# A change to a kernel

A Trainium2 kernel in raw Bass. Each change is traced through the code before it is run; then its result is given, and at the end why.

## The inputs

From the reference program:

~~~python
kernel_name = 'mk_dlrm_tower_d1_rec_r8_df1f7a'
~~~

The reference program's inputs, by name, type and shape:

~~~text
r_dense_t: float32 [2048, 256]
ids: int32 [2048, 26]
tbl_0: float32 [12500, 64]
tbl_1: float32 [1250, 64]
tbl_2: float32 [125000, 64]
tbl_3: float32 [1250, 64]
tbl_4: float32 [1000, 64]
tbl_5: float32 [12500, 64]
tbl_6: float32 [1000, 64]
tbl_7: float32 [12500, 64]
tbl_8: float32 [125000, 64]
tbl_9: float32 [1000, 64]
tbl_10: float32 [1250, 64]
tbl_11: float32 [1000, 64]
tbl_12: float32 [1250, 64]
tbl_13: float32 [1000, 64]
tbl_14: float32 [1000, 64]
tbl_15: float32 [12500, 64]
tbl_16: float32 [125000, 64]
tbl_17: float32 [12500, 64]
tbl_18: float32 [12500, 64]
tbl_19: float32 [1000, 64]
tbl_20: float32 [1000, 64]
tbl_21: float32 [12500, 64]
tbl_22: float32 [1000, 64]
tbl_23: float32 [1000, 64]
tbl_24: float32 [1000, 64]
tbl_25: float32 [12500, 64]
W_top1: float32 [768, 512]
b_top1: float32 [512]
W_top2: float32 [512, 256]
b_top2: float32 [256]
W_top3: float32 [256, 1]
L0_rec_Wd: float32 [128, 256]
L0_rec_gd: float32 [128]
L0_rec_bd: float32 [128]
L0_rec_Ws: float32 [128, 64]
L0_rec_gs: float32 [128]
L0_rec_bs: float32 [128]
L0_rec_Wsi: float32 [32, 26]
L0_rec_gsi: float32 [32]
L0_rec_bsi: float32 [32]
L0_rec_Wl: float32 [512, 528]
L0_rec_gl: float32 [512]
L0_rec_bl: float32 [512]
~~~

## The kernel

This version passes the check below. Parts that the changes do not touch are left out, as marked.

~~~python
import numpy as np
import concourse.bass as bass
from concourse import mybir
from contextlib import ExitStack
VOCABS = [12500, 1250, 125000, 1250, 1000, 12500, 1000, 12500, 125000, 1000, 1250, 1000, 1250,
          1000, 1000, 12500, 125000, 12500, 12500, 1000, 1000, 12500, 1000, 1000, 1000, 12500]
B, NS, D, E, P, KD = 2048, 26, 64, 128, 32, 256
OUT_LN, DIMS, H1, H2 = 512, 384, 512, 256
TB = 128
NT = B // TB
J = 4
G = TB // J
CH = 4
GC = G // CH
JN = J * NS
JP = J * P
W34 = P + 2
TW = J * W34
NPAIR = NS // 2
EPS = 1e-5
N_EXT = P + 2
K4 = N_EXT + P // 2
# ... lines 23 to 31 left out
def build(nc, ids, tables, dT, WdT, gd, bd, Ws, gs, bs, WsiT, gsi, bsi, WlT, glc, blc,
# ... lines 33 to 37 left out
    X = mybir.AxisListType.X
    ctx = ExitStack()
    with ctx:
        def sb(name, shape, dt=fp32):
            return ctx.enter_context(nc.sbuf_tensor(name, shape, dt))
# ... lines 43 to 46 left out
        ident = sb("ident", [128, 128])
        ones = sb("ones", [128, 128])
        avg = sb("avg", [128, 128])
        eps = sb("eps", [128, 2])
# ... lines 51 to 55 left out
        lhs0 = sb("lhs0", [128, E])
        lhs1 = sb("lhs1", [128, E])
        wsi4 = sb("wsi4", [JN, P])
        wsisum = sb("wsisum", [JN, 1])
        mixw = sb("mixw", [JN, J, P])
# ... lines 61 to 75 left out
        w1 = sb("w1", [128, 5, H1])
        w2 = sb("w2", [128, 4, H2])
        w3 = sb("w3", [128, 2])
        b1 = sb("b1", [128, 4])
        b2 = sb("b2", [128, 2])
        dt_all = sb("dt_all", [128, 2, B])
# ... lines 82 to 84 left out
        xrstd = sb("xrstd", [TB, NT])
        xr = sb("xr", [TB, 2, 4, E])
        x_all = sb("x_all", [E, B])
        sx_all = sb("sx_all", [TB, NT])
        idx_all = sb("idx_all", [TB, NT, NS], i32)
        idx = [sb(f"idx{v}", [TB, NS], i32) for v in range(2)]
        e_sb = [sb(f"e_sb{v}", [TB, NS * D]) for v in range(2)]
        eT = sb("eT", [128, NPAIR, TB])
        ege = sb("ege", [TB, NS, D])
# ... lines 94 to 100 stand in the diff
        sq = sb("sq", [E, 2, 512])
        ssq = sb("ssq", [E, 2, 16])
        sd2 = sb("sd2", [E, 2, 16])
        rstd2 = sb("rstd2", [E, 2, 16])
        T = sb("T", [E, G, TW])
        zs = [sb(f"zs{v}", [JP, G, W34]) for v in range(2)]
        zb = [sb(f"zb{v}", [TB, P, W34]) for v in range(2)]
        cz = sb("cz", [TB, 5 * 128])
        xt = sb("xt", [128, 5, TB])
# ... lines 110 to 114 left out
        hT = sb("hT", [128, 3, 2, TB])
        h1T = sb("h1T", [128, 4, 2 * TB])
        h2T = sb("h2T", [128, 2, 2 * TB])
        y_sb = sb("y_sb", [1, B])
        pA = ps("pA", [128, 2, 512])
        pM = ps("pM", [128, 512])
        pY = ps("pY", [128, 2, 512])
        pZ = ps("pZ", [128, 4, 256])
        pW = ps("pW", [128, 512])
# ... lines 124 to 131 left out
        late_dve = sem("late_dve")
# ... lines 133 to 143 left out
        sp_step = sem("sp_step")
# ... lines 145 to 147 left out
        gathered = [sem(f"gathered{v}") for v in range(2)]
# ... lines 149 to 151 left out
        ege_ready = sem("ege_ready")
        var1_ready = sem("var1_ready")
        sd1_ready = sem("sd1_ready")
        scaled = sem("scaled")
        es_stored = [sem(f"es_stored{v}") for v in range(2)]
        en_loaded = [sem(f"en_loaded{v}") for v in range(2)]
        mix_full = sem("mix_full")
        m_ready = sem("m_ready")
        y_full = sem("y_full")
# ... lines 161 to 164 left out
        t_ready = sem("t_ready")
        xcol_ready = sem("xcol_ready")
        z_full = sem("z_full")
# ... lines 168 to 170 left out
        zb_loaded = [sem(f"zb_loaded{v}") for v in range(2)]
        cz_dve = sem("cz_dve")
        cz_act = sem("cz_act")
        pair_full = sem("pair_full")
        xt_ready = sem("xt_ready")
# ... lines 176 to 181 left out
        hT_ready = sem("hT_ready")
        h1_full = sem("h1_full")
        h1_ready = sem("h1_ready")
        h2_full = sem("h2_full")
        h2_ready = sem("h2_ready")
        top_full = sem("top_full")
        y_ready = sem("y_ready")
        y_stored = sem("y_stored")
# ... lines 190 to 209 stand in the diff
            return bass.AP(tensor=base.tensor, offset=base.offset + size * W34, ap=[base.ap[0]] + free)
        early_dmas = [
            (ws[:, :], Ws), (vecs[:, 2:3], gs), (lhs0[D:D + 1, :], bs), (lhs1[0:1, :], bs),
            (wsi4[0:NS, :], WsiT), (wsi4[NS:2 * NS, :], WsiT), (wsi4[2 * NS:3 * NS, :], WsiT),
            (wsi4[3 * NS:4 * NS, :], WsiT),
        ]
        dense_dmas = [(wd[:, :, :], WdT.rearrange("(k p) e -> p k e", p=128)), (vecs[:, 0:1], gd), (vecs[:, 1:2], bd)]
        late_dmas = [
# ... lines 218 to 222 left out
            (w1[:, 0:3, :], W1[0:DIMS, :].rearrange("(k p) m -> p k m", p=128)),
            (w1[:, 3:5, :], W1[OUT_LN:OUT_LN + KD, :].rearrange("(k p) m -> p k m", p=128)),
            (w2[:, :, :], W2.rearrange("(k p) m -> p k m", p=128)),
            (w3[:, :], W3c), (b1[:, :], b1c), (b2[:, :], b2c),
        ]
        W_EARLY, W_DENSE, W_LATE = (16 * len(dmas) for dmas in (early_dmas, dense_dmas, late_dmas))
        XC = B // 512
        def x_bank(c):
            return (pY if c < 2 else pA)[:, c % 2, :]
        def xt_bank(c):
            return pW if c % 2 else pM
        @block.sync
        def _(sp):
            sp.dma_start(idx_all[:, :, :], ids.rearrange("(t p) n -> p t n", p=TB)).then_inc(ids_in, 16)
            sp.wait_ge(consts_ready, 1)
            for dst, src in early_dmas:
                sp.dma_start(dst, src).then_inc(w_early, 16)
            for dst, src in dense_dmas:
                sp.dma_start(dst, src).then_inc(w_dense, 16)
            for h in range(2):
                half = slice(B // 2 * h, B // 2 * (h + 1))
                sp.dma_start(dt_all[:, :, half], dT[:, half].rearrange("(k p) b -> p k b", p=128))\
                    .then_inc(dt_in[h], 16)
            for dst, src in late_dmas:
                sp.dma_start(dst, src).then_inc(w_late, 16)
            def tile(i, u):
                t = 2 * i + u
                v = 1 - u
                if exists(t - 1):
                    sp.wait_ge(zs_act, 32 * t)
                    sp.wait_ge(zs_dve, 32 * t)
                    sp.sem_inc(sp_step, 1)
                    sp.dma_start(z_dram[bass.ds(t - 1, 1)].rearrange("o g j p q -> (o j p) g q"),
                                 zs[v][:, :, :]).then_inc(zs_stored[v], 16)
                    sp.wait_ge(zs_stored[v], 16 * (i + u))
                    sp.sem_inc(sp_step, 1)
                    if later(t - 2):
                        sp.wait_ge(cz_dve, 7 * (t - 2))
                        sp.sem_inc(sp_step, 1)
                        sp.wait_ge(cz_act, 2 * (t - 2))
                    sp.sem_inc(sp_step, 1)
                    sp.dma_start(zb[v][:, :, :],
# ... lines 265 to 275 stand in the diff
                    sp.sem_inc(sp_step, 1)
                    sp.dma_start(en_sb[v][:, :, :],
                                 e_dram[bass.ds(t + 1, 1)].rearrange("o (g k) d -> (o k) g d", k=JN))\
                      .then_inc(en_loaded[v], 16)
            tiles(sp, tile)
            sp.wait_ge(y_ready, NT // 2)
            sp.dma_start(y_out.rearrange("b o -> o b"), y_sb[:, :]).then_inc(y_stored, 16)
            sp.wait_ge(y_stored, 16)
        @block.gpsimd
        def _(pool):
            nc.gpsimd.memset(ident[:, :], 0.0).then_inc(prep_pool, 1)
# ... lines 287 to 290 left out
            nc.gpsimd.affine_select(out=blockmask[:, :], in_=blockmask[:, :], compare_op=ALU.is_ge, fill=0.0,
                                    base=0, pattern=[[-NS, J]], channel_multiplier=1).then_inc(prep_pool, 1)
            pool.wait_ge(prep_pool, 4)
            nc.gpsimd.affine_select(out=blockmask[:, :], in_=blockmask[:, :], compare_op=ALU.is_ge, fill=0.0,
                                    base=NS - 1, pattern=[[NS, J]], channel_multiplier=-1).then_inc(prep_pool, 1)
            pool.wait_ge(ids_in, 16)
            def gather(i, v):
                t = 2 * i + v
                if later(16 * NS * i):
                    pool.wait_ge(gathered[v], 16 * NS * i)
# ... lines 301 to 308 stand in the diff
                        out=e_sb[v][:, n * D:(n + 1) * D], out_offset=None, in_=tables[n],
                        in_offset=bass.IndirectOffsetOnAxis(ap=idx[v][:, n:n + 1], axis=0))\
                        .then_inc(gathered[v], 16)
            gather(0, 0)
            gather(0, 1)
            with pool.Fori(1, NT // 2) as i:
# ... lines 315 to 317 left out
        def _(pe):
            mm = nc.tensor.matmul
# ... lines 320 to 322 left out
            mm(pW[:, 0:D], avg[:, :], ws[:, :], start=True, stop=True).then_inc(prep_pe, 1)
# ... lines 324 to 332 left out
            for c in range(XC + 2):
                if c < XC:
                    pe.wait_ge(dt_in[2 * c // XC], 16)
                    for a in range(4):
                        t = 4 * c + a
                        for k in range(2):
                            last = mm(x_bank(c)[:, E * a:E * (a + 1)], dt_all[:, k, TB * t:TB * (t + 1)], wd[:, k, :],
                                      start=(k == 0), stop=(k == 1))
                    last.then_inc(x_raw, 1)
                if c >= 2:
# ... lines 343 to 349 left out
                    last.then_inc(x_tr, 1)
            def late():
                pe.wait_ge(w_late, W_LATE)
                pe.wait_ge(late_dve, 1)
                pe.wait_ge(x_out, XC)
                for k in range(5):
                    for h in range(2):
                        last = mm(pM[:, 4 * k + 2 * h:4 * k + 2 * h + 2], selT_sb[:, h, 128 * k:128 * (k + 1)],
                                  gb[:, :], start=True, stop=True)
                last.then_inc(late_pe, 1)
                for t in range(NT):
                    last = mm(pW[:, t:t + 1], x_all[:, TB * t:TB * (t + 1)], ones[:, 0:1], start=True, stop=True)
                last.then_inc(late_pe, 1)
                pe.wait_ge(late_dve, 2)
                for k in range(5):
                    rows = 128 if k < 4 else K4
                    last = mm(pZ[0:K4, 0:2, :], dext[0:rows, k, :], wl[0:rows, k, :], start=(k == 0), stop=(k == 4))
                last.then_inc(late_pe, 1)
            def tile(i, u):
# ... lines 369 to 371 left out
                def z_fill(c, f):
                    tz, c1 = (t, c - 1) if c else (t - 1, CH - 1)
                    if not exists(tz):
                        return
                    if f == 0:
                        pe.wait_ge(t_ready, 8 * tz + 2 * c1 + 2)
                        pe.wait_ge(xcol_ready, 4 * tz + c1 + 1)
                    if later(32 * tz + 8 * c1 + 4 * f):
                        pe.wait_ge(zs_act, 32 * tz + 8 * c1 + 4 * f)
                        pe.wait_ge(zs_dve, 32 * tz + 8 * c1 + 4 * f)
                    for a in range(4):
# ... lines 383 to 404 stand in the diff
                        return
                    if q < 2:
                        pe.wait_ge(et_ready, 4 * s + q + 3)
                    else:
                        pe.wait_ge(ege_ready, 4 * s + q - 1)
                    for a in range(4 * q, min(4 * q + 4, NPAIR)):
# ... lines 411 to 440 stand in the diff
                    last.then_inc(out_full, 1)
                def z_transpose():
                    if not exists(t - 2):
                        return
                    pe.wait_ge(z_ready, t - 1)
                    for k in range(3):
# ... lines 447 to 537 stand in the diff
            def copy(out, in_, **k):
                return nc.scalar.activation(out, in_, ACT.Copy, **k)
            act.wait_ge(w_dense, W_DENSE)
            act.wait_ge(consts_ready, 2)
            for c in range(XC + 1):
                if c < XC:
# ... lines 544 to 549 left out
                    nc.scalar.activation(xsd[:, 4 * c:4 * c + 4], xss[:, 4 * c:4 * c + 4], ACT.Sqrt,
                                         bias=eps[:, 0:1], scale=1.0 / E).then_inc(x_sd, 1)
                if c >= 1:
                    act.wait_ge(x_tr, c)
                    nc.scalar.activation(x_all[:, 512 * (c - 1):512 * c], xt_bank(c - 1)[:, :], ACT.Identity,
                                         bias=vecs[:, 1:2], scale=vecs[:, 0:1]).then_inc(x_out, 1)
            def tile(i, u):
# ... lines 557 to 559 left out
                def z_copy(c, f):
                    tz, c1, w = (t, c - 1, u) if c else (t - 1, CH - 1, v)
                    if not exists(tz):
                        return
                    if c1 == 0 and f == 0 and later(16 * i):
                        act.wait_ge(zs_stored[w], 16 * i)
                    act.wait_ge(z_full, 8 * tz + 2 * c1 + f + 1)
                    g = GC * c1 + 4 * f
                    for j in range(2):
# ... lines 569 to 575 stand in the diff
                    if q == 0 and later(4 * s):
# ... lines 577 to 659 stand in the diff
        @block.vector
        def _(dve):
            V = nc.vector
            chain = [0]
# ... lines 664 to 669 left out
            V.memset(eps[:, 0:1], EPS).then_inc(consts_ready, 1)
# ... lines 671 to 686 left out
            V.tensor_scalar(wscg2[:, :, :], wsc2[:, :, :], vecs[:, 2:3], None, ALU.mult).then_inc(prep_dve, 1)
# ... lines 688 to 691 left out
            V.tensor_scalar(wd[:, 1, :], wd[:, 1, :], wdsum[:, 1:2], None, ALU.add).then_inc(prep_dve, 1)
# ... lines 693 to 707 left out
            for c in range(XC):
                dve.wait_ge(x_sq, c + 1)
                V.tensor_reduce(xss[:, 4 * c:4 * c + 4], xsq[:, c % 2, :, :], X, ALU.add).then_inc(x_ssq, 1)
# ... lines 711 to 720 left out
            def late():
# ... lines 722 to 738 left out
                ins.then_inc(late_dve, 1)
# ... lines 740 to 744 left out
                V.scalar_tensor_tensor(wlg[0:K4, 4, :], wl[0:K4, 4, :], pg[0:K4, 0, 4:5],
                                       pZ[0:K4, 0:2, :].rearrange("p a m -> p (a m)"), ALU.mult, ALU.add)\
                    .then_inc(late_dve, 1)
            def tile(i, u):
# ... lines 749 to 751 left out
                def z_copy(c, f):
                    tz, c1, w = (t, c - 1, u) if c else (t - 1, CH - 1, v)
                    if not exists(tz):
                        return
                    if c1 == 0 and f == 0 and later(16 * i):
                        dve.wait_ge(zs_stored[w], 16 * i)
                    dve.wait_ge(z_full, 8 * tz + 2 * c1 + f + 1)
                    g = GC * c1 + 4 * f
                    for j in range(2, 4):
                        quad = slice(P * j, P * (j + 1))
                        V.tensor_copy(zs[w][quad, g:g + 4, 0:P], pZ[quad, :, quad]).then_inc(zs_dve, 1)
                        V.tensor_copy(zs[w][quad, g:g + 4, P:W34], pZ[quad, :, JP + j:TW:J]).then_inc(zs_dve, 1)
                def ln1_product(q):
                    if not exists(s):
                        return
                    if q == 0:
                        dve.wait_ge(gathered[v], 16 * NS * (i + u + 1))
                    dve.wait_ge(gram_full, 4 * s + q + 1)
                    a, n = 512 * q, min(512, NS * D - 512 * q)
# ... lines 771 to 798 stand in the diff
                    V.tensor_copy(cz[:, 496:512], zb[v][:, 0:16, P]).then_inc(cz_dve, 1)
# ... lines 800 to 806 stand in the diff
                    V.bn_stats(bn6[:, :], pW[:, :]).then_inc(bn_ready, 1)
# ... lines 808 to 813 stand in the diff
                    if later(t - 1):
                        dve.wait_ge(zt_full, t - 1)
                    V.tensor_scalar(z_sb[:, :], pW[:, 0:DIMS], mv[:, 0:1], rstd3[:, 0:1], ALU.subtract, ALU.mult)\
                        .then_inc(z_ready, 1)
                for c in range(CH):
                    n = 4 * t + c
                    z_copy(c, 0)
                    if exists(t):
                        for h in range(2):
                            dve.wait_ge(sq_ready, 2 * n + h + 1)
# ... lines 824 to 831 stand in the diff
                        dve.wait_ge(rstd2_ready, n + 1)
                        if later(8 * t + 2 * c - 6):
                            dve.wait_ge(z_full, 8 * t + 2 * c - 6)
                        for h in range(2):
                            V.tensor_tensor(T[:, GC * c + h:GC * (c + 1):2, 0:JP].rearrange("e k (j p) -> e k j p", p=P),
# ... lines 837 to 851 stand in the diff
    from concourse.bass_utils import run_bass_kernel_spmd as run
    nc = bacc.Bacc("TRN2", target_bir_lowering=False, num_devices=1)
    blocks = pair_blocks()
# ... lines 855 to 889 left out
    e_dram = nc.dram_tensor("e_dram", (NT, TB * NS, D), mybir.dt.float32, kind="Internal").ap()
# ... lines 891 to 894 left out
~~~

## The check

Each version is built for the chip and then run in the instruction-level simulator with its race detector on. The run must end, and the outputs must be finite and agree with the reference within bounds. A version can fail by a data race, a semaphore race, a deadlock, NaN or inf, wrong values, a read of memory that it has not written, or a refusal by the build. The simulator fills memory that was never written with NaN and refuses most reads of bytes that still belong to an earlier tile. The race detector takes semaphore waits and drains, with what follows from them, as order. Queue order serves between TensorE's matmuls and transposes, except in the row-tile case below; on another engine it does not order a compute instruction's write after an earlier compute instruction's read, whatever the distance. It also counts as data races, when nothing orders them, two engines on one PSUM bank and 32-partition quadrant, reads included; two matmuls from different row tiles of one tiling mode into one bank and quadrant; and two Pool instructions in which different Q7 cores both read or both write the same 16 partitions, the cores being counted from each operand's start partition. A wait on an engine's compute instruction covers its earlier compute instructions. Most reads of SBUF or PSUM bytes last written under another tensor's name are refused, padding included.

## Change 1, to the kernel above

~~~diff
--- before.py
+++ after.py
@@ -94,7 +94,7 @@
         var1 = sb("var1", [TB, NS])
         sd1 = sb("sd1", [TB, NS])
         rstd1 = sb("rstd1", [TB, NS])
-        es_sb = [sb(f"es_sb{v}", [TB, NS * D]) for v in range(2)]
+        es_sb = [sb(f"es_sb{v}", [TB, NS, D]) for v in range(2)]
         en_sb = [sb(f"en_sb{v}", [JN, G, D]) for v in range(2)]
         m0 = [sb(f"m0_{v}", [128, 512]) for v in range(2)]
         m1 = [sb(f"m1_{v}", [128, 512]) for v in range(2)]
@@ -190,20 +190,24 @@
         block = ctx.enter_context(nc.Block())
         def exists(t):
             return not isinstance(t, int) or 0 <= t < NT
+        def is_tile(t, k):
+            return isinstance(t, int) and t == k
         def later(n):
             return not isinstance(n, int) or n > 0
         def tiles(eng, tile, late=None):
             tile(-1, 1)
             if late:
                 late()
-            tile(0, 0)
-            tile(0, 1)
-            with eng.Fori(1, NT // 2 - 1) as i:
+            for i in (0, 1):
+                tile(i, 0)
+                tile(i, 1)
+            with eng.Fori(2, NT // 2 - 1) as i:
                 tile(i, 0)
                 tile(i, 1)
             for i in (NT // 2 - 1, NT // 2):
                 tile(i, 0)
                 tile(i, 1)
+            tile(NT // 2 + 1, 0)
         def rects(v, size):
             base = zb[v][:, 0:1, 0:1]
             free = [[2 * size * (W34 + 1), P // (2 * size)]] + ([[W34, size], [1, size]] if size > 1 else [])
@@ -265,11 +269,13 @@
                                  z_dram[bass.ds(t - 1, 1)].rearrange("o g j p q -> (o g j) p q"))\
                       .then_inc(zb_loaded[v], 16)
                 if exists(t + 1):
-                    sp.wait_ge(scaled, t + 2)
-                    sp.sem_inc(sp_step, 1)
-                    sp.dma_start(e_dram[bass.ds(t + 1, 1)].rearrange("o (b n) d -> (o b) (n d)", n=NS),
-                                 es_sb[v][:, :]).then_inc(es_stored[v], 16)
-                    sp.wait_ge(es_stored[v], 16 * (i + u + 1))
+                    for h in range(2):
+                        half = slice(NS // 2 * h, NS // 2 * (h + 1))
+                        sp.wait_ge(scaled, 2 * (t + 1) + h + 1)
+                        sp.sem_inc(sp_step, 1)
+                        sp.dma_start(e_dram[bass.ds(t + 1, 1)].rearrange("o (b n) d -> (o b) n d", n=NS)[:, half, :],
+                                     es_sb[v][:, half, :]).then_inc(es_stored[v], 16)
+                    sp.wait_ge(es_stored[v], 32 * (i + u + 1))
                     sp.sem_inc(sp_step, 1)
                     if later(4 * t):
                         sp.wait_ge(mix_full, 4 * t)
@@ -301,8 +307,8 @@
                 nc.gpsimd.tensor_copy(idx[v][:, :], idx_all[:, bass.ds(t, 1), :].rearrange("p o n -> p (o n)"))\
                   .then_inc(idx_ready, 1)
                 pool.wait_ge(idx_ready, t + 1)
-                if later(t - 1):
-                    pool.wait_ge(scaled, t - 1)
+                if later(2 * (t - 1)):
+                    pool.wait_ge(scaled, 2 * (t - 1))
                 pool.sem_inc(pool_step, 1)
                 for n in range(NS):
                     pool.indirect_dma_start(
@@ -383,22 +389,24 @@
                         g = GC * c1 + 4 * f + a
                         last = mm(pZ[:, a, 0:TW], T[:, g, 0:JP], T[:, g, :], start=True, stop=True)
                     last.then_inc(z_full, 1)
-                def ln1_transpose(q):
+                def ln1_transpose(s, w, si, q):
                     if not exists(s):
                         return
                     if q == 0:
-                        pe.wait_ge(gathered[v], 16 * NS * (i + u + 1))
+                        pe.wait_ge(gathered[w], 16 * NS * (si + 1))
                     if q < 2:
                         if later(4 * s):
                             pe.wait_ge(ege_ready, 4 * s)
                         else:
                             pe.wait_ge(x_scaled, XC)
                             pe.wait_ge(prep_dve, 4)
+                        if later(s - 2):
+                            pe.wait_ge(xt_ready, s - 2)
                     else:
                         pe.wait_ge(et_ready, 4 * s + q - 1)
                     for a in range(4 * q, min(4 * q + 4, NPAIR)):
                         last = nc.tensor.transpose(pA[:, q % 2, 128 * (a - 4 * q):128 * (a - 4 * q + 1)],
-                                                   e_sb[v][:, 128 * a:128 * (a + 1)], ident[:, :])
+                                                   e_sb[w][:, 128 * a:128 * (a + 1)], ident[:, :])
                     last.then_inc(tr_full, 1)
                 def ln1_gram(q):
                     if not exists(s):
@@ -411,30 +419,55 @@
                         last = mm(pA[:, q % 2, 128 * (a - 4 * q):128 * (a - 4 * q + 1)], eT[:, a, :], gram[:, :],
                                   start=True, stop=True)
                     last.then_inc(gram_full, 1)
-                def pairs_first():
+                def mix(t, n, c, w, ti):
+                    if not exists(t):
+                        return
+                    if c == 0:
+                        pe.wait_ge(en_loaded[w], 16 * (ti + 1))
+                        if not later(t):
+                            pe.wait_ge(late_dve, 3)
+                    if later(2 * n):
+                        pe.wait_ge(m_ready, 2 * n)
+                    for k in range(4):
+                        g = GC * c + 2 * k
+                        last = mm(pM[:, 128 * k:128 * (k + 1)], en_sb[w][:, g:g + 2, :],
+                                  mixw[:, :, :], start=True, stop=True)
+                    last.then_inc(mix_full, 1)
+                def project(c):
+                    if not exists(t):
+                        return
+                    n = 4 * t + c
+                    pe.wait_ge(m_ready, 2 * n + 2)
+                    for h in range(2):
+                        if later(2 * n + h - 1):
+                            pe.wait_ge(t_ready, 2 * n + h - 1)
+                        if h == 0:
+                            mm(pY[:, 0, :], lhs0[0:D + 1, :], m0[c % 2][0:D + 1, :], start=True, stop=True)\
+                                .then_inc(y_full, 1)
+                        else:
+                            mm(pY[:, 1, :], lhs1[:, :], m1[c % 2][:, :], start=True, stop=True)\
+                                .then_inc(y_full, 1)
+                def pairs():
                     if not exists(t - 1):
                         return
                     pe.wait_ge(cz_dve, 7 * t)
                     pe.wait_ge(cz_act, 2 * t)
-                    if u == 1 and exists(t - 3):
-                        pe.wait_ge(h2_ready, 2 * i)
-                    elif later(3 * (t - 1)):
-                        pe.wait_ge(hT_ready, 3 * (t - 1))
-                    for k in range(4):
-                        last = nc.tensor.transpose(pW[:, 128 * k:128 * (k + 1)], cz[:, 128 * k:128 * (k + 1)],
-                                                   ident[:, :])
+                    if exists(s):
+                        pe.wait_ge(ege_ready, 4 * (s + 1))
+                    for k in range(5):
+                        last = nc.tensor.transpose(pA[:, k // 4, 128 * (k % 4):128 * (k % 4 + 1)],
+                                                   cz[:, 128 * k:128 * (k + 1)], ident[:, :])
                     last.then_inc(pair_full, 1)
-                def pairs_second():
-                    if not exists(t - 1):
-                        return
-                    pe.wait_ge(xt_ready, 2 * t - 1)
-                    nc.tensor.transpose(pW[:, 0:128], cz[:, 512:640], ident[:, :]).then_inc(pair_full, 1)
                 def wl_product():
                     if not exists(t - 1):
                         return
-                    pe.wait_ge(xt_ready, 2 * t)
-                    if u == 1 and exists(t - 3):
-                        pe.wait_ge(y_ready, i)
+                    pe.wait_ge(xt_ready, t)
+                    if u == 1 and later(4 * i) and exists(t - 3):
+                        pe.wait_ge(h1_ready, 4 * i)
+                    elif u == 0 and exists(t - 4):
+                        pe.wait_ge(y_ready, i - 1)
+                    elif exists(t - 2):
+                        pe.wait_ge(hT_ready, 3 * (t - 1))
                     for k in range(5):
                         rows = 128 if k < 4 else K4
                         last = mm(pW[:, :], xt[0:rows, k, :], wlg[0:rows, k, :], start=(k == 0), stop=(k == 4))
@@ -447,91 +480,81 @@
                         last = nc.tensor.transpose(pW[:, 128 * k:128 * (k + 1)], z_sb[:, 128 * k:128 * (k + 1)],
                                                    ident[:, :])
                     last.then_inc(zt_full, 1)
-                def mlp_first(half):
+                def mlp_first(m):
                     if not (u == 1 and exists(t - 3)):
                         return
-                    if half == 0:
+                    if m == 0:
                         pe.wait_ge(hT_ready, 3 * (t - 1))
-                    else:
-                        pe.wait_ge(h1_ready, 4 * (i - 1) + 2)
-                    for a in range(2):
-                        m = 2 * half + a
-                        for k in range(5):
-                            rhs = hT[:, k, :, :] if k < 3 else dt_all[:, k - 3, bass.ds(TB * (t - 3), 2 * TB)]
-                            last = mm(pW[:, 256 * a:256 * (a + 1)], w1[:, k, 128 * m:128 * (m + 1)], rhs,
-                                      start=(k == 0), stop=(k == 4))
+                    elif m >= 2:
+                        pe.wait_ge(h1_ready, 4 * (i - 1) + m - 1)
+                    for k in range(5):
+                        rhs = hT[:, k, :, :] if k < 3 else dt_all[:, k - 3, bass.ds(TB * (t - 3), 2 * TB)]
+                        last = mm(pW[:, 256 * (m % 2):256 * (m % 2 + 1)], w1[:, k, 128 * m:128 * (m + 1)], rhs,
+                                  start=(k == 0), stop=(k == 4))
                     last.then_inc(h1_full, 1)
-                def mlp_second():
-                    if not (u == 1 and exists(t - 3)):
-                        return
-                    pe.wait_ge(h1_ready, 4 * i)
-                    for m in range(2):
-                        for k in range(4):
-                            last = mm(pW[:, 256 * m:256 * (m + 1)], w2[:, k, 128 * m:128 * (m + 1)], h1T[:, k, :],
-                                      start=(k == 0), stop=(k == 3))
+                def mlp_second(m):
+                    if not (u == 0 and exists(t - 4)):
+                        return
+                    if m == 0:
+                        pe.wait_ge(h1_ready, 4 * (i - 1))
+                        if exists(t - 2):
+                            pe.wait_ge(hT_ready, 3 * (t - 1))
+                    for k in range(4):
+                        last = mm(pW[:, 256 * m:256 * (m + 1)], w2[:, k, 128 * m:128 * (m + 1)], h1T[:, k, :],
+                                  start=(k == 0), stop=(k == 3))
                     last.then_inc(h2_full, 1)
                 def mlp_third():
-                    if not (u == 1 and exists(t - 3)):
-                        return
-                    pe.wait_ge(h2_ready, 2 * i)
-                    if exists(t - 1):
-                        pe.wait_ge(xt_ready, 2 * t)
+                    if not (u == 0 and exists(t - 4)):
+                        return
+                    pe.wait_ge(h2_ready, 2 * (i - 1))
                     for k in range(2):
                         last = mm(pW[0:1, 0:256], w3[:, k:k + 1], h2T[:, k, :], start=(k == 0), stop=(k == 1))
                     last.then_inc(top_full, 1)
+                if is_tile(t, -1):
+                    for q in range(4):
+                        ln1_transpose(0, 0, 0, q)
+                if is_tile(t, 0):
+                    mix(0, 0, 0, 0, 0)
                 for c in range(CH):
                     n = 4 * t + c
+                    z_fill(c, 0)
                     if c == 0:
                         z_transpose()
-                    if c == 2:
-                        mlp_second()
-                    if c == 3:
-                        mlp_third()
-                    if exists(t):
-                        if c == 0:
-                            pe.wait_ge(en_loaded[u], 16 * (i + 1))
-                        if c == 0 and not later(t):
-                            pe.wait_ge(late_dve, 3)
-                        if later(2 * n):
-                            pe.wait_ge(m_ready, 2 * n)
-                        for k in range(4):
-                            g = GC * c + 2 * k
-                            last = mm(pM[:, 128 * k:128 * (k + 1)], en_sb[u][:, g:g + 2, :],
-                                      mixw[:, :, :], start=True, stop=True)
-                        last.then_inc(mix_full, 1)
-                    z_fill(c, 0)
-                    if exists(t):
-                        pe.wait_ge(m_ready, 2 * n + 2)
-                        for h in range(2):
-                            if later(2 * n + h - 1):
-                                pe.wait_ge(t_ready, 2 * n + h - 1)
-                            if h == 0:
-                                mm(pY[:, 0, :], lhs0[0:D + 1, :], m0[c % 2][0:D + 1, :], start=True, stop=True)\
-                                    .then_inc(y_full, 1)
-                            else:
-                                mm(pY[:, 1, :], lhs1[:, :], m1[c % 2][:, :], start=True, stop=True)\
-                                    .then_inc(y_full, 1)
+                    project(c)
                     if c == 0:
-                        ln1_transpose(0)
-                        ln1_transpose(1)
-                    if c == 1:
+                        if is_tile(t, 0):
+                            for q in range(4):
+                                ln1_transpose(1, 1, 0, q)
                         ln1_gram(0)
                         ln1_gram(1)
+                    if c == 1:
+                        mlp_first(0)
+                        mlp_second(0)
                     if c == 2:
-                        pairs_first()
+                        mlp_first(2)
+                        mlp_second(1)
                     if c == 3:
+                        if later(t + 1):
+                            ln1_transpose(t + 2, u, i + 1, 0)
+                            ln1_transpose(t + 2, u, i + 1, 1)
                         wl_product()
+                    if c < 3:
+                        mix(t, n + 1, c + 1, u, i)
+                    elif not is_tile(s, 0):
+                        mix(s, n + 1, 0, v, i + u)
                     z_fill(c, 1)
                     if c == 0:
-                        ln1_transpose(2)
-                        ln1_transpose(3)
-                        mlp_first(0)
-                    if c == 1:
                         ln1_gram(2)
                         ln1_gram(3)
+                    if c == 1:
                         mlp_first(1)
                     if c == 2:
-                        pairs_second()
+                        pairs()
+                        mlp_first(3)
+                        mlp_third()
+                    if c == 3 and later(t + 1):
+                        ln1_transpose(t + 2, u, i + 1, 2)
+                        ln1_transpose(t + 2, u, i + 1, 3)
             tiles(pe, tile, late)
         @block.scalar
         def _(act):
@@ -569,7 +592,7 @@
                         quad = slice(P * j, P * (j + 1))
                         copy(zs[w][quad, g:g + 4, 0:P], pZ[quad, :, quad]).then_inc(zs_act, 1)
                         copy(zs[w][quad, g:g + 4, P:W34], pZ[quad, :, JP + j:TW:J]).then_inc(zs_act, 1)
-                def ln1_copy(q):
+                def ln1_copy(s, q):
                     if not exists(s):
                         return
                     act.wait_ge(tr_full, 4 * s + q + 1)
@@ -577,83 +600,107 @@
                         act.wait_ge(gram_full, 4 * s)
                     a, n = 4 * q, min(4, NPAIR - 4 * q)
                     copy(eT[:, a:a + n, :], pA[:, q % 2, 0:128 * n]).then_inc(et_ready, 1)
+                def mixed(t, n, c):
+                    if not exists(t):
+                        return
+                    act.wait_ge(mix_full, n + 1)
+                    if later(2 * (n - 1)):
+                        act.wait_ge(y_full, 2 * (n - 1))
+                    copy(m0[c % 2][0:D, :], pM[0:D, :]).then_inc(m_ready, 1)
+                    copy(m1[c % 2][D:128, :], pM[D:128, :]).then_inc(m_ready, 1)
+                    if later(8 * t + 2 * c - 6):
+                        act.wait_ge(z_full, 8 * t + 2 * c - 6)
+                    copy(T[:, GC * c:GC * (c + 1), JP:JP + J],
+                         x_all[:, bass.ds(TB * t + 32 * c, 32)].rearrange("e (g j) -> e g j", j=J))\
+                        .then_inc(xcol_ready, 1)
+                def relu_first(m):
+                    if not (u == 1 and exists(t - 3)):
+                        return
+                    act.wait_ge(h1_full, 4 * (i - 1) + m + 1)
+                    if m == 0 and later(2 * (i - 1)):
+                        act.wait_ge(h2_full, 2 * (i - 1))
+                    nc.scalar.activation(h1T[:, m, :], pW[:, 256 * (m % 2):256 * (m % 2 + 1)], ACT.Relu,
+                                         bias=b1[:, m:m + 1]).then_inc(h1_ready, 1)
+                def relu_second(m):
+                    if not (u == 0 and exists(t - 4)):
+                        return
+                    act.wait_ge(h2_full, 2 * (i - 2) + m + 1)
+                    if m == 0 and later(i - 2):
+                        act.wait_ge(top_full, i - 2)
+                    nc.scalar.activation(h2T[:, m, :], pW[:, 256 * m:256 * (m + 1)], ACT.Relu,
+                                         bias=b2[:, m:m + 1]).then_inc(h2_ready, 1)
+                if is_tile(t, -1):
+                    for q in range(4):
+                        ln1_copy(0, q)
+                if is_tile(t, 0):
+                    mixed(0, 0, 0)
                 for c in range(CH):
                     n = 4 * t + c
+                    z_copy(c, 0)
                     if c == 0 and exists(t - 2):
                         act.wait_ge(zt_full, t - 1)
-                        if later(2 * (i - 1)):
-                            act.wait_ge(h1_full, 2 * (i - 1))
+                        if later(4 * (i - 1)):
+                            act.wait_ge(h1_full, 4 * (i - 1))
                         for k in range(3):
                             nc.scalar.activation(hT[:, k, u, :], pW[:, 128 * k:128 * (k + 1)], ACT.Identity,
                                                  bias=bl_sb[:, k:k + 1], scale=gl_sb[:, k:k + 1]).then_inc(hT_ready, 1)
-                    if c == 2 and exists(t - 1):
-                        act.wait_ge(zb_loaded[v], 16 * (i + u))
-                        if later(2 * (t - 1)):
-                            act.wait_ge(pair_full, 2 * (t - 1))
-                        copy(cz[:, 0:256].rearrange("b (r c) -> b r c", c=16), zb[v][:, 16:32, 0:16]).then_inc(cz_act, 1)
-                        copy(cz[:, 256:384].rearrange("b (s r c) -> b s r c", r=8, c=8), rects(v, 8)).then_inc(cz_act, 1)
-                    if c == 2 and u == 1 and exists(t - 3):
-                        act.wait_ge(h2_full, i)
-                        if later(i - 1):
-                            act.wait_ge(top_full, i - 1)
-                        for m in range(2):
-                            nc.scalar.activation(h2T[:, m, :], pW[:, 256 * m:256 * (m + 1)], ACT.Relu,
-                                                 bias=b2[:, m:m + 1]).then_inc(h2_ready, 1)
-                    if c == 3 and u == 1 and exists(t - 3):
-                        act.wait_ge(top_full, i)
-                        copy(y_sb[:, bass.ds(TB * (t - 3), 2 * TB)], pW[0:1, 0:256]).then_inc(y_ready, 1)
-                    if exists(t):
-                        act.wait_ge(mix_full, n + 1)
-                        if later(2 * (n - 1)):
-                            act.wait_ge(y_full, 2 * (n - 1))
-                        copy(m0[c % 2][0:D, :], pM[0:D, :]).then_inc(m_ready, 1)
-                        copy(m1[c % 2][D:128, :], pM[D:128, :]).then_inc(m_ready, 1)
-                        if later(8 * t + 2 * c - 6):
-                            act.wait_ge(z_full, 8 * t + 2 * c - 6)
-                        copy(T[:, GC * c:GC * (c + 1), JP:JP + J],
-                             x_all[:, bass.ds(TB * t + 32 * c, 32)].rearrange("e (g j) -> e g j", j=J))\
-                            .then_inc(xcol_ready, 1)
-                    z_copy(c, 0)
                     if exists(t):
                         for h in range(2):
                             act.wait_ge(y_full, 2 * n + h + 1)
                             if later(2 * n + h - 1):
                                 act.wait_ge(ssq_ready, 2 * n + h - 1)
                             nc.scalar.activation(sq[:, h, :], pY[:, h, :], ACT.Square).then_inc(sq_ready, 1)
-                    if c == 0:
-                        ln1_copy(0)
-                        ln1_copy(1)
                     if exists(t):
                         act.wait_ge(ssq_ready, 2 * n + 2)
                         if later(n):
                             act.wait_ge(rstd2_ready, n)
                         nc.scalar.activation(sd2[:, :, :], ssq[:, :, :], ACT.Sqrt, bias=eps[:, 1:2]).then_inc(sd2_ready, 1)
+                    if c == 0 and is_tile(t, 0):
+                        for q in range(4):
+                            ln1_copy(1, q)
+                    if c == 1:
+                        if exists(s):
+                            act.wait_ge(var1_ready, 4 * s + 3)
+                            nc.scalar.activation(sd1[:, :], var1[:, :], ACT.Sqrt, bias=eps[:, 0:1])\
+                                .then_inc(sd1_ready, 1)
+                        relu_first(0)
+                        relu_second(0)
+                    if c == 2:
+                        relu_first(2)
+                        relu_second(1)
+                    if c == 3 and later(t + 1):
+                        ln1_copy(t + 2, 0)
+                        ln1_copy(t + 2, 1)
+                    if c < 3:
+                        mixed(t, n + 1, c + 1)
+                    elif not is_tile(s, 0):
+                        mixed(s, n + 1, 0)
+                    if c == 2 and exists(t - 1):
+                        act.wait_ge(zb_loaded[v], 16 * (i + u))
+                        if later(t - 1):
+                            act.wait_ge(pair_full, t - 1)
+                        copy(cz[:, 0:256].rearrange("b (r c) -> b r c", c=16), zb[v][:, 16:32, 0:16]).then_inc(cz_act, 1)
+                        copy(cz[:, 256:384].rearrange("b (s r c) -> b s r c", r=8, c=8), rects(v, 8)).then_inc(cz_act, 1)
                     if c == 3 and exists(t - 1):
                         act.wait_ge(ln3_ready, 2 * t - 1)
                         nc.scalar.activation(sd3[:, :], mv[:, 1:2], ACT.Sqrt, bias=eps[:, 0:1]).then_inc(sd3_ready, 1)
+                    z_copy(c, 1)
+                    if c == 1:
+                        relu_first(1)
                     if c == 2 and exists(t - 1):
-                        act.wait_ge(pair_full, 2 * t - 1)
+                        act.wait_ge(pair_full, t)
                         if later(t - 1):
                             act.wait_ge(out_full, t - 1)
-                        copy(xt[:, 0:4, :], pW[:, :]).then_inc(xt_ready, 1)
-                    z_copy(c, 1)
-                    if c == 0:
-                        ln1_copy(2)
-                        ln1_copy(3)
-                    if c == 2 and exists(t - 1):
-                        act.wait_ge(pair_full, 2 * t)
-                        copy(xt[0:K4, 4, :], pW[0:K4, 0:128]).then_inc(xt_ready, 1)
-                    if c < 2 and u == 1 and exists(t - 3):
-                        act.wait_ge(h1_full, 2 * (i - 1) + c + 1)
-                        if c == 0 and later(i - 1):
-                            act.wait_ge(h2_full, i - 1)
-                        for a in range(2):
-                            m = 2 * c + a
-                            nc.scalar.activation(h1T[:, m, :], pW[:, 256 * a:256 * (a + 1)], ACT.Relu,
-                                                 bias=b1[:, m:m + 1]).then_inc(h1_ready, 1)
-                    if c == 1 and exists(s):
-                        act.wait_ge(var1_ready, 3 * s + 2)
-                        nc.scalar.activation(sd1[:, :], var1[:, :], ACT.Sqrt, bias=eps[:, 0:1]).then_inc(sd1_ready, 1)
+                        copy(xt[:, :, :].rearrange("p k b -> p (k b)"),
+                             pA[:, :, :].rearrange("p h b -> p (h b)")[:, 0:5 * TB]).then_inc(xt_ready, 1)
+                    if c == 2:
+                        relu_first(3)
+                    if c == 2 and u == 0 and exists(t - 4):
+                        act.wait_ge(top_full, i - 1)
+                        copy(y_sb[:, bass.ds(TB * (t - 4), 2 * TB)], pW[0:1, 0:256]).then_inc(y_ready, 1)
+                    if c == 3 and later(t + 1):
+                        ln1_copy(t + 2, 2)
+                        ln1_copy(t + 2, 3)
             def late():
                 act.wait_ge(w_late, W_LATE)
             tiles(act, tile, late)
@@ -771,28 +818,37 @@
                     flat = ege[:, :, :].rearrange("b n d -> b (n d)")
                     V.tensor_tensor(flat[:, a:a + n], pA[:, q % 2, 0:n], e_sb[v][:, a:a + n], ALU.mult)\
                         .then_inc(ege_ready, 1)
-                def ln1_finish():
+                def ln1_sum(h):
                     if not exists(s):
                         return
+                    half = slice(NS // 2 * h, NS // 2 * (h + 1))
                     dve.wait_ge(ege_ready, 4 * s + 4)
-                    V.tensor_reduce(var1[:, :], ege[:, :, :], X, ALU.add).then_inc(var1_ready, 1)
-                    dve.wait_ge(var1_ready, 3 * s + 1)
+                    V.tensor_reduce(var1[:, half], ege[:, half, :], X, ALU.add).then_inc(var1_ready, 1)
+                def ln1_guard():
+                    if not exists(s):
+                        return
+                    dve.wait_ge(var1_ready, 4 * s + 2)
                     V.tensor_scalar(var1[:, :], var1[:, :], 0.0, None, ALU.max).then_inc(var1_ready, 1)
-                    compact()
+                def ln1_scale():
+                    if not exists(s):
+                        return
                     dve.wait_ge(sd1_ready, s + 1)
                     V.reciprocal(rstd1[:, :], sd1[:, :]).then_inc(var1_ready, 1)
-                    dve.wait_ge(var1_ready, 3 * s + 3)
-                    if later(16 * (i + u)):
-                        dve.wait_ge(es_stored[v], 16 * (i + u))
-                    V.tensor_tensor(es_sb[v][:, :].rearrange("b (n d) -> b n d", d=D),
-                                    e_sb[v][:, :].rearrange("b (n d) -> b n d", d=D),
-                                    rstd1[:, :].unsqueeze(2).to_broadcast([TB, NS, D]), ALU.mult).then_inc(scaled, 1)
+                    dve.wait_ge(var1_ready, 4 * s + 4)
+                    if later(32 * (i + u)):
+                        dve.wait_ge(es_stored[v], 32 * (i + u))
+                    for h in range(2):
+                        half = slice(NS // 2 * h, NS // 2 * (h + 1))
+                        V.tensor_tensor(es_sb[v][:, half, :],
+                                        e_sb[v][:, :].rearrange("b (n d) -> b n d", d=D)[:, half, :],
+                                        rstd1[:, half].unsqueeze(2).to_broadcast([TB, NS // 2, D]), ALU.mult)\
+                            .then_inc(scaled, 1)
                 def compact():
                     if not exists(t - 1):
                         return
                     dve.wait_ge(zb_loaded[v], 16 * (i + u))
-                    if later(2 * (t - 1)):
-                        dve.wait_ge(pair_full, 2 * (t - 1))
+                    if later(t - 1):
+                        dve.wait_ge(pair_full, t - 1)
                     V.tensor_copy(cz[:, 384:448].rearrange("b (s r c) -> b s r c", r=4, c=4), rects(v, 4)).then_inc(cz_dve, 1)
                     V.tensor_copy(cz[:, 448:480].rearrange("b (s r c) -> b s r c", r=2, c=2), rects(v, 2)).then_inc(cz_dve, 1)
                     V.tensor_copy(cz[:, 480:496], rects(v, 1)).then_inc(cz_dve, 1)
@@ -800,7 +856,7 @@
                     V.tensor_copy(cz[:, 512 + N_EXT:512 + K4], zb[v][:, 16:32, P]).then_inc(cz_dve, 1)
                     V.tensor_copy(cz[:, 512:512 + P], zb[v][:, :, P + 1]).then_inc(cz_dve, 1)
                     V.tensor_copy(cz[:, 512 + P:512 + P + 1], sx_all[:, bass.ds(t - 1, 1)]).then_inc(cz_dve, 1)
-                def ln3():
+                def ln3_statistics():
                     if not exists(t - 1):
                         return
                     dve.wait_ge(out_full, t)
@@ -808,6 +864,9 @@
                     dve.wait_ge(bn_ready, t)
                     dve.sem_inc(dve_step, 1)
                     V.bn_aggr(mv[:, :], bn6[:, :]).then_inc(ln3_ready, 1)
+                def ln3_rows():
+                    if not exists(t - 1):
+                        return
                     dve.wait_ge(sd3_ready, t)
                     V.reciprocal(rstd3[:, :], sd3[:, :]).then_inc(ln3_ready, 1)
                     dve.wait_ge(ln3_ready, 2 * t)
@@ -824,8 +883,8 @@
                             V.tensor_reduce(ssq[:, h, :], sq[:, h, :].rearrange("e (b p) -> e b p", p=P), X, ALU.add)\
                                 .then_inc(ssq_ready, 1)
                     if c == 1:
-                        ln1_product(0)
-                        ln1_product(1)
+                        ln1_sum(1)
+                        ln1_guard()
                     if exists(t):
                         dve.wait_ge(sd2_ready, n + 1)
                         V.reciprocal(rstd2[:, :, :], sd2[:, :, :]).then_inc(rstd2_ready, 1)
@@ -837,15 +896,22 @@
                                             pY[:, h, :].rearrange("e (k j p) -> e k j p", j=J, p=P),
                                             rstd2[:, h, :].rearrange("e (k j) -> e k j", j=J).unsqueeze(3)
                                             .to_broadcast([E, 4, J, P]), ALU.mult).then_inc(t_ready, 1)
+                    if c == 0:
+                        ln1_product(0)
+                        ln1_product(1)
+                    if c == 2:
+                        compact()
                     if c == 3:
-                        ln3()
+                        ln3_statistics()
                     z_copy(c, 1)
-                    if c == 1:
+                    if c == 0:
                         ln1_product(2)
                         ln1_product(3)
-                        ln1_finish()
-                        if not exists(s):
-                            compact()
+                        ln1_sum(0)
+                    if c == 1:
+                        ln1_scale()
+                    if c == 3:
+                        ln3_rows()
             tiles(dve, tile, late)
 def kernel(**inputs):
     import concourse.bacc as bacc
~~~

### Trace

1. Hunks in order.
- `es_sb` becomes [TB, NS, D], same bytes.
- `tiles`: i = 0, 1 unrolled, `Fori(2, 7)`, extra `tile(9, 0)` (t = 18).
- SP: `e_dram` store in two halves; `scaled` 2 and `es_stored` 32 per tile.
- Pool: `scaled` wait doubled.
- PE: `ln1_transpose` a tile earlier; `pairs` moves to `pA` (one `pair_full` per tile); `mlp_first(m)`, `mlp_second(m)` one increment per m, each half of `pW`; new order.
- ACT: `mixed`, `relu_first`, `relu_second`, one `xt` copy from `pA`.
- DVE: `ln1_sum`, `ln1_guard`, `ln1_scale` (`var1_ready` 4 per tile); `ln3` split; new order.

The definitions of t, v, s in PE, ACT and DVE are left out; usage gives t = 2i+u, v = 1-u, s = t+1.

2. Loop bounds. In the loop t = 4..13, so t-4 >= 0 and t+2 <= 15: a symbolic `exists` is true throughout. t = 18 runs `z_transpose` only if `exists(16)`, false; `mlp_second` and `mlp_third` run for t-4 = 14. `y_ready` rises at t = 4, 6, ..., 18, eight times, matching `NT // 2`.

3. SP and Pool. At t = -1 (i = -1, u = 1): waits `scaled` 1 and 2, then `es_stored[0] >= 32`, both DMAs. DVE waits `es_stored[v] >= 32*(i+u)` before rewriting: at t = 1, s = 2, v = 0 gives 32, the store of s = 0. Gather t waits `scaled >= 2(t-1)`, both halves of tile t-2. PE reads of `e_sb` for that tile precede it through `tr_full`, `et_ready`, `gram_full`. The second store for a slot cannot be issued before the first wait passed, so 32 has one meaning.

4. Prologue, t = -1. PE transposes s = 0: q = 0, 1 wait `x_scaled >= XC`; q = 2, 3 wait `et_ready` 1, 2, raised by ACT's `ln1_copy(0, q)`. `ln1_gram` follows in c = 0, DVE products, `ln1_sum(0)`, then c = 1 `ln1_sum(1)`, guard (`var1_ready` 3), ACT sqrt waits 3, `ln1_scale` waits 4. At c = 3 `later(0)` is false, so tile 1 is transposed at t = 0, c = 0, waiting `ege_ready >= 4`, met at t = -1. ACT's copies follow sqrt of n = 0, which needs only `project(0)`. No cycle.

5. `pA` per tile t: grams of s (c = 0), `pairs` (c = 2, banks 0 and 1), transposes of t+2 (c = 3).
- `pairs` waits `ege_ready >= 4(s+1)`, all DVE reads of the grams. At t = 15, 16 the last products (s = 15, t = 14) were waited at t = 14, and the previous `xt` copy by `wl_product`'s `xt_ready >= t`.
- `ln1_transpose(t+2)` q < 2 waits `xt_ready >= s-2 = t`, the `xt` copy of this tile, and `ege_ready >= 4(t+2)`.
- Grams q < 2 wait `et_ready >= 4s+q+3`; q >= 2 wait `ege_ready`.
- The `xt` copy reads `pA` flat columns 0:640, all written by five transposes. The k = 4 transpose reads `cz[:, 512:640]` as the old `pairs_second` did. The Trainium skill page "PSUM — Partial Sum Buffer" forbids two engines on one bank and quadrant; no DVE access to `pA` remains open here.

6. `pM`: `mix` for n+1 waits `m_ready >= 2(n+1)`, ACT's copies of n. `mixed` waits `mix_full >= n+1` and `y_full >= 2(n-1)` for the `m0` slot. At t = 0 `mix(0,0,0,0,0)` waits `late_dve >= 3`. `mix(s, n+1, 0, v, i+u)` waits `en_loaded[v] >= 16(i+u+1)`: t = 0 gives slot 1, 16. SP's load needs `scaled` from DVE at c = 1 and `mix_full >= 4t`, both earlier. In `mixed(s, ., 0)` the `T` write waits `z_full >= 8s-6 = 8t+2`, the fills of chunk (t, 0) at c = 1. Closed by counts.

7. `pW` on an even tile (t = 4, i = 2): `z_transpose` waits `z_ready >= 3`, DVE's last read of tile 3's product. `mlp_second(0)` waits `h1_ready >= 4` and `hT_ready >= 9` (ACT's reads at t = 2, 3, 4). It writes `pW[:, 0:256]` and raises `h2_full` to 1; `relu_second(0)` waits 1 and reads the same half.

8. Does `mlp_second(1)` collide with that read? `pW` is `[128, 512]` fp32, 2 KiB per partition, one bank. `mlp_second(1)` at c = 2 writes `pW[:, 256:512]`, and its waits sit under `if m == 0`, so none apply. Order could come through PE's earlier waits. ACT order in c = 1: squares, sqrt, `relu_second(0)`, `mixed(t, n+1, 2)`, `z_copy(1,1)`. PE c = 2 starts with `z_fill(2,0)`, which waits `xcol_ready >= 4t+2` and `zs_act >= 32t+8`, then `project(2)` waits `m_ready >= 2n+2` with n = 4t+2, that is 8t+6. That count comes from `mixed` for n = 4t+2, issued after `relu_second(0)`. A wait on an engine's compute instruction covers its earlier compute instructions, so the read is ordered before the write.

9. Rest of the even tile. `relu_second(1)` waits `h2_full >= 2`. `mlp_third` waits `h2_ready >= 2(i-1) = 2`, both reads. `wl_product` waits `y_ready >= i-1 = 1`, the `y_sb` copy. At t = 0, 2: t = 2 waits `hT_ready >= 3`. At t = 16 the same lines hold.

10. t = 18: `project` returns at once, as `exists(18)` is false; `z_fill`, `z_transpose`, `mix` and `pairs` return too (`z_fill(0, f)` has tz = 17). PE then runs `mlp_second(0)`, then `mlp_second(1)` with no wait between. ACT's `relu_second(0)` waits `h2_full >= 15` and reads `pW[:, 0:256]` while the matmuls write `pW[:, 256:512]`: same bank, all quadrants, two engines, nothing ordering them. The cover of step 8 is absent. t = 16 has the same gap: `project(2)` returns, `z_fill(1,1)` and `z_fill(2,0)` have tz = 16 and return. `mlp_second(1)` again follows with no ACT wait.

11. Odd tiles, t = 3 (i = 1): does it come earlier? PE c = 1: `mlp_first(0)` writes half 0, `h1_full` = 1, then `mix`, `z_fill(1,1)`, `mlp_first(1)` writes half 1 with no own wait (m = 1 is neither 0 nor >= 2). ACT's `relu_first(0)` reads half 0 after its sqrt of c = 1. PE's waits between: `mix` for n+1 = 4t+2 waits `m_ready >= 8t+4`, from `mixed` of 4t+1, issued in ACT's c = 0; `z_fill(1,1)` waits `zs_act >= 32t+4`, ACT's `z_copy(1,0)`, issued at the start of c = 1, before `relu_first(0)`; its `zs_dve` wait covers DVE's `z_copy(1,0)`, also early. None covers `relu_first(0)`. The ACT read and the `mlp_first(1)` write share the bank unordered in both directions: ACT waits only `h1_full >= 1`. The conflict is present from t = 3.

12. Same pattern further on: `mlp_first(2)` waits `h1_ready >= 1` only, yet `project(2)` covers ACT only up to `mixed`, which precedes `relu_first(1)`, a read of half 1. That is a second unordered pair. The old code filled both halves before one `h1_full` increment and waited `h1_ready + 2`.

13. DVE remainder: `ln1_sum(0)` overwrites `var1` after `sd1_ready` was waited in the prior tile; `compact` waits `pair_full >= t-1`; `ln3_rows` follows `sd3_ready`. These close.

14. Weighing. No deadlock or count error was found before t = 3. The first fault is the bank conflict on `pW` between `relu_first(0)` on ACT and `mlp_first(1)` on PE at t = 3, unordered on every schedule; steps 12 and 10 repeat it later. The forecast is a data race of the PSUM bank kind.

Verdict before the run: it fails with a data race (chance of passing: 3 in 100).

### Result

The version failed with a data race.

~~~text
PsumBankConflict: PSUM bank conflict (core 0): Activation READ(pW) and the earlier PE WRITE(pW) both use PSUM bank 7, partitions 0-31, and nothing orders them: the earlier instruction is PE instruction #440 and engine Activation is only synchronized with PE instructions through #428.
Prior Instruction I-1367 :  PE Matmult out=[dt.float32@pW_set+256:[[512, 128], [1, 256]]] in=[dt.float32@dt_all_set:[[4096, 128], [1, 256]], dt.float32@w1_set+1664:[[2560, 128], [1, 128]]] start_tensor_calc=False stop_tensor_calc=False tile_size=(128, 128) tile_position=(0, 0) 
Current Instruction I-2820 : ACT Activation wait:S[h1_full]>=1 out=[dt.float32@h1T_set:[[1024, 128], [1, 256]]] in=[dt.float32@pW_set:[[512, 128], [1, 256]], dt.float32@b1_set:[[4, 128], [1, 1]], 1, 0] func=ActivationFunctionType.Relu  update:S[h1_ready]++1
~~~

## Trying a fix

Step 11 found it: PE #440 is the k = 3, m = 1 matmul of `mlp_first(1)` (`w1_set+1664`, `pW_set+256`); ACT's `h1_full >= 1` covers PE only through #428. Steps 12 and 10 name the same slip. Each later half must await the preceding ReLU.

~~~diff
--- before.py
+++ after.py
@@ -486,6 +486,6 @@
                     if m == 0:
                         pe.wait_ge(hT_ready, 3 * (t - 1))
-                    elif m >= 2:
-                        pe.wait_ge(h1_ready, 4 * (i - 1) + m - 1)
+                    else:
+                        pe.wait_ge(h1_ready, 4 * (i - 1) + m)
                     for k in range(5):
                         rhs = hT[:, k, :, :] if k < 3 else dt_all[:, k - 3, bass.ds(TB * (t - 3), 2 * TB)]
@@ -500,4 +500,6 @@
                         if exists(t - 2):
                             pe.wait_ge(hT_ready, 3 * (t - 1))
+                    else:
+                        pe.wait_ge(h2_ready, 2 * (i - 2) + 1)
                     for k in range(4):
                         last = mm(pW[:, 256 * m:256 * (m + 1)], w2[:, k, 128 * m:128 * (m + 1)], h1T[:, k, :],
~~~

Each `mlp_first` half now waits for the previous ReLU's read of `pW`, and `mlp_second(1)` waits for `relu_second(0)`, also at t = 16 and 18. The awaited ACT instructions depend only on PE work issued earlier, so no cycle appears; at i = 2 the `h2_ready` count is 1. No space is added. A second fault hidden behind the first, perhaps in the reordered `pA` or DVE work, is the main remaining risk. Chance of passing: 86 in 100.

The patched version passed the check.

The run confirms the repair as a whole under the simulator; it was not run on a chip. It cures the fault: PE gives up filling one half of `pW` while ACT reads the other. In the loop `project(2)` already orders `mlp_second(1)`, so its new wait matters at t = 16 and 18. The `h1_ready` edit also closes `mlp_first(3)` at t = 17, where `pairs` returns. No hunk was tested alone. Two sentences before the run are too wide: `mlp_first(0)` keeps only its `hT_ready` wait, and the awaited ACT instructions also come after ACT's wait on `ssq_ready`, which DVE raises. The patched run ended, so no deadlock came of it.

## Why change 1 failed

The rule is in the Trainium skill page "PSUM — Partial Sum Buffer": two engines on one bank and quadrant need an order, even on disjoint columns.

The kernel before the change filled both halves, raised `h1_full` once, and waited `h1_ready >= 4 * (i - 1) + 2` before refilling.

By the same page, a chip (not run) raises a collision error and returns wrong reads when the accesses overlap.

The trace in hindsight. The forecast before the first run was right, and step 11 decided it.

Step 4 says the sqrt of n = 0 "needs only `project(0)`"; it also waits `ssq_ready >= 2` from DVE.

The later faults follow from the code but were not reported by a run. Step 12's pair stays open even with `z_fill(2,0)`'s `zs_act >= 32t+8`, since `z_copy(1,1)` precedes `relu_first(1)`. The trace missed `mlp_first(3)` at t = 17: its `h1_ready` wait covers ACT only through `relu_first(1)`, and `pairs`, whose `cz_act` wait covers `relu_first(2)` on earlier odd tiles, returns there. The patched version orders all of these.

Step 1 inferred t, v and s from left-out lines; the message's offsets agree with t = 3.

To carry over. When a PSUM fill that signalled once is split into pieces with an increment each, check whether the pieces share a 2 KiB bank and a 32-partition quadrant. If they do, each later matmul must be ordered after the other engine's read of the earlier piece, by its own wait or by one that already covers it, or that read must wait for the later matmul. Check this in the tail tiles too, where the neighbouring waits drop out.
